# A change to a kernel

A Trainium2 kernel in raw Bass. Each change is traced through the code before it is run; then its result is given, and at the end why.

## The inputs

The reference program's inputs, by name, type and shape:

~~~text
r_dense_features: float32 [2048, 128]
ids: int32 [2048, 26]
tbl_0: float32 [1250, 128]
tbl_1: float32 [1250, 128]
tbl_2: float32 [1000, 128]
tbl_3: float32 [125000, 128]
tbl_4: float32 [12500, 128]
tbl_5: float32 [1000, 128]
tbl_6: float32 [1250, 128]
tbl_7: float32 [1250, 128]
tbl_8: float32 [12500, 128]
tbl_9: float32 [1250, 128]
tbl_10: float32 [1000, 128]
tbl_11: float32 [1250, 128]
tbl_12: float32 [1000, 128]
tbl_13: float32 [1000, 128]
tbl_14: float32 [1000, 128]
tbl_15: float32 [1000, 128]
tbl_16: float32 [1250, 128]
tbl_17: float32 [1250, 128]
tbl_18: float32 [12500, 128]
tbl_19: float32 [1000, 128]
tbl_20: float32 [1250, 128]
tbl_21: float32 [12500, 128]
tbl_22: float32 [1250, 128]
tbl_23: float32 [1000, 128]
tbl_24: float32 [12500, 128]
tbl_25: float32 [1000, 128]
W_top1: float32 [607, 512]
b_top1: float32 [512]
W_top2: float32 [512, 256]
b_top2: float32 [256]
W_top3: float32 [256, 1]
~~~

## The kernel

This version passes the check below.

~~~python
from contextlib import ExitStack
import concourse.bass as bass
from concourse import mybir
F32 = mybir.dt.float32
F32R = mybir.dt.float32r
I32 = mybir.dt.int32
U32 = mybir.dt.uint32
ALU = mybir.AluOpType
ACT = mybir.ActivationFunctionType
P = 128
LOOKUP_TABLES = [2, 5, 10, 12, 13, 14, 15, 19]
ROWS = 45
def build(nc, aps, out):
    ids = aps["ids"]
    B, NTAB = ids.shape
    D = aps["r_dense_features"].shape[1]
    assert D == P
    F = NTAB + 1
    NA = F - 1
    H1 = aps["W_top1"].shape[1]
    H2 = aps["W_top2"].shape[1]
    PAIRS = F * (F - 1) // 2
    TILE = P
    T = 4
    RS = T * TILE
    HALF = RS // 2
    NB = B // RS
    NTILE = B // TILE
    NL = len(LOOKUP_TABLES)
    GATHER_TABLES = [f for f in range(NTAB) if f not in LOOKUP_TABLES]
    NG = len(GATHER_TABLES)
    VP = 125
    KT = aps[f"tbl_{LOOKUP_TABLES[0]}"].shape[0] // VP
    assert all(aps[f"tbl_{f}"].shape[0] == VP * KT for f in LOOKUP_TABLES)
    VP16 = VP // 16 * 16
    CH = 2
    KC = KT // CH
    QUAD = 4
    QW = 32
    NI = HALF // QUAD
    GROUPS_STEP = 8
    STEPS = NI // GROUPS_STEP
    TSTEPS = STEPS // 2
    PER_BANK = 4
    K_PAIR = [(k, min(P, PAIRS - k)) for k in range(0, PAIRS, P)]
    KX = len(K_PAIR)
    NU = 4
    COUPLES_OF = [range(NA // 2 * b // NU, NA // 2 * (b + 1) // NU) for b in range(NU)]
    assert max(len(c) for c in COUPLES_OF) <= 4
    PAIR0 = [F * a - a * (a + 1) // 2 for a in range(F)]
    FEAT = [0] + [f + 1 for f in GATHER_TABLES]
    XGROUPS = [list(range(g, min(g + 4, len(FEAT)))) for g in range(0, len(FEAT), 4)]
    NX = len(XGROUPS)
    RING = 3
    WARM_UP = 16
    assert (NL, NX, TSTEPS, H1 // P, H2 // P) == (8, 5, 4, 4, 2)
    def stages():
        def rows(r, t, *groups):
            for g in groups:
                yield "rows", r, t, g
        def layer(stage, H, *blocks):
            for n in blocks:
                yield stage, H // 2, H % 2, n
        every = range(NX)
        for r in range(NB):
            A, B = 2 * r - 2, 2 * r - 1
            yield "lookup", r, 0, 0
            if r:
                yield from layer("layer2", A, 0, 1)
            yield "lookup", r, 1, 0
            if r:
                yield from layer("layer3", A, 0)
                yield from layer("unblock", B, *range(NU))
            yield "lookup", r, 2, 0
            yield "lookup", r, 3, 0
            if r:
                yield from layer("pairs", B, *range(len(K_PAIR)))
            yield "lookup", r, 4, 0
            if r:
                yield from layer("layer1", B, 0, 1)
            yield "lookup", r, 5, 0
            if r:
                yield from layer("layer1", B, 2, 3)
            yield from rows(r, 0, *every)
            yield "lookup", r, 6, 0
            if r:
                yield from layer("layer2", B, 0, 1)
            yield "lookup", r, 7, 0
            if r:
                yield from layer("layer3", B, 0)
            yield from rows(r, 1, 0)
            for s in range(TSTEPS):
                yield "products", r, 0, s
                if s < 3:
                    yield from rows(r, 1, s + 1)
            yield from rows(r, 1, 4)
            for s in range(TSTEPS):
                yield "products", r, 1, s
                yield from rows(r, 2, s)
            yield from rows(r, 2, 4)
            A, B = 2 * r, 2 * r + 1
            yield from layer("unblock", A, *range(NU))
            if r < NB - 1:
                for s in range(TSTEPS):
                    yield "products", r, 2, s
                    if s == 2:
                        yield from layer("pairs", A, *range(len(K_PAIR)))
                    yield from rows(r, 3, s)
                yield from rows(r, 3, 4)
                for s in range(TSTEPS):
                    yield "products", r, 3, s
                    yield from layer("layer1", A, s)
            else:
                for s in range(TSTEPS):
                    yield "products", r, 2, s
                    if s == 2:
                        yield from layer("pairs", A, *range(len(K_PAIR)))
                yield from layer("layer1", A, *range(H1 // P))
                yield from layer("layer2", A, 0, 1)
                yield from layer("layer3", A, 0)
                yield from rows(r, 3, *every)
                for s in range(TSTEPS):
                    yield "products", r, 3, s
                yield from layer("unblock", B, *range(NU))
                yield from layer("pairs", B, *range(len(K_PAIR)))
                yield from layer("layer1", B, *range(H1 // P))
                yield from layer("layer2", B, 0, 1)
                yield from layer("layer3", B, 0)
    RING_STAGES = ("rows", "lookup", "unblock", "pairs", "layer1", "layer2", "layer3")
    USE = {}
    for stage in stages():
        if stage[0] in RING_STAGES:
            USE[stage] = len(USE)
    def filled(*stage):
        return USE[stage] + 1
    with ExitStack() as ctx:
        def sb(name, shape, dt=F32):
            return ctx.enter_context(nc.sbuf_tensor(name, shape, dt))
        def sem(name):
            return ctx.enter_context(nc.semaphore(name))
        ident = sb("ident", [P, P])
        ids_all = sb("ids_all", [P, NTILE, NTAB], I32)
        ids_round_i = sb("ids_round_i", [NTAB, RS], I32)
        ids_round = sb("ids_round", [NTAB, RS], F32R)
        pick = sb("pick", [NTAB, NTAB], F32R)
        vrow_i = sb("vrow_i", [VP, KT], I32)
        vrow = sb("vrow", [VP, KT])
        table_hi = sb("table_hi", [VP, NL, KT, D], F32R)
        table_lo = sb("table_lo", [VP, NL, KT, D], F32R)
        onehot = sb("onehot", [VP, CH, KC, RS], F32R)
        rows = sb("rows", [P, ROWS, D])
        dense = sb("dense", [P, 2, D])
        XT = sb("xt", [D, RS, QW])
        A = sb("A", [P, NA, NI])
        pairs = sb("pairs", [NI, QUAD, PAIRS])
        x = sb("x", [P, KX, HALF])
        h1 = sb("h1", [P, H1 // P, HALF])
        h2 = sb("h2", [P, H2 // P, HALF])
        w1 = sb("w1", [P, 1 + KX, H1])
        w2 = sb("w2", [P, H1 // P, H2])
        w3 = sb("w3", [P, H2 // P])
        b1 = sb("b1", [P, H1 // P])
        b2 = sb("b2", [P, H2 // P])
        early_a = A[:].rearrange("p a g -> p (a g)")
        y_row = pairs[0:1].rearrange("p j x -> p (j x)")[:, 0:HALF]
        W = KT * D
        h1_flat, w1_flat, w2_flat = (t[:].rearrange("p k s -> p (k s)") for t in (h1, w1, w2))
        assert ROWS - 2 * NG >= KT
        late_rows = rows[:, 2 * NG:2 * NG + KT, :].rearrange("p k d -> p (k d)")
        raw_places = [h1_flat[:, 0:W], early_a[:, 0:W], w1_flat[:, 0:W], w1_flat[:, W:2 * W], w2_flat[:, 0:W], late_rows]
        NRAW = len(raw_places)
        raw = [raw_places[m % NRAW][0:VP].rearrange("p (k d) -> p k d", k=KT) for m in range(NL)]
        w1_again = w2_flat[:, 0:H1]
        ring = ctx.enter_context(nc.psum_tensor("ring", [P, RING, 512], F32))
        idb = ctx.enter_context(nc.psum_tensor("idb", [P, RS], F32))
        gram = ctx.enter_context(nc.psum_tensor("gram", [P, 2, 2, 512], F32))
        ids_landed = sem("ids_landed")
        ids_round_landed = sem("ids_round_landed")
        ids_round_ready = sem("ids_round_ready")
        pick_ready = sem("pick_ready")
        idb_ready = sem("idb_ready")
        rows_landed = [sem(f"rows_landed{q}") for q in range(3)]
        dense_landed = [sem(f"dense_landed{q}") for q in range(2)]
        raw_landed = [sem(f"raw_landed{m}") for m in range(NL)]
        w1_landed = sem("w1_landed")
        weights_landed = sem("weights_landed")
        const_ready = sem("const_ready")
        vrow_ready = sem("vrow_ready")
        pads_cleared = sem("pads_cleared")
        hi_ready = sem("hi_ready")
        lo_ready = sem("lo_ready")
        w1_ready = sem("w1_ready")
        onehot_ready = sem("onehot_ready")
        first_chunk_used = sem("first_chunk_used")
        ring_filled = sem("ring_filled")
        ring_emptied = sem("ring_emptied")
        gram_ready = sem("gram_ready")
        gram_act = sem("gram_act")
        gram_dve = sem("gram_dve")
        y_stored = sem("y_stored")
        block = ctx.enter_context(nc.Block())
        def xt_features(t):
            return XT[:, t * TILE:(t + 1) * TILE, :].rearrange("d s f -> d f s")
        def dense_of(h):
            return XT[:, h * HALF:(h + 1) * HALF, 0].rearrange("d (i j) -> d j i", j=QUAD)
        def product_views(t, s, j):
            g0 = (t % 2 * TSTEPS + s) * GROUPS_STEP
            dst = A[QW * j:QW * (j + 1), :, g0:g0 + GROUPS_STEP].rearrange("b a (u g) -> b u g a", g=PER_BANK)
            src = gram[QW * j:QW * (j + 1), s % 2, :, 0:PER_BANK * QUAD * NA].rearrange(
                "b u (g x) -> b u g x", g=PER_BANK)[:, :, :, NA * j:NA * (j + 1)]
            return dst, src
        def step_index(r, t, s):
            return (r * T + t) * TSTEPS + s
        @block.sync
        def _(sp):
            def load_ids_round(r):
                if r:
                    sp.wait_ge(ids_round_ready, r)
                sp.dma_start(ids_round_i[:], aps["ids_t"][:, r * RS:(r + 1) * RS]).then_inc(ids_round_landed, 16)
            def load_raw(m):
                if m >= NRAW:
                    sp.wait_ge(lo_ready, m - NRAW + 1)
                src = aps[f"tbl_{LOOKUP_TABLES[m]}"].rearrange("(p k) d -> p k d", k=KT)
                for part in (slice(0, VP16), slice(VP16, VP)):
                    sp.dma_start(raw[m][part], src[part]).then_inc(raw_landed[m], 16)
            def load_dense(k):
                if k >= 2:
                    sp.wait_ge(ring_filled, filled("rows", (k - 2) // T, (k - 2) % T, 0))
                sp.dma_start(dense[:, k % 2], aps["r_dense_features"][k * TILE:(k + 1) * TILE, :]).then_inc(
                    dense_landed[k % 2], 16)
            sp.dma_start(ids_all[:], ids.rearrange("(t p) f -> p t f", p=P)).then_inc(ids_landed, 16)
            load_ids_round(0)
            for m in range(NL):
                load_raw(m)
                if m == 3:
                    load_dense(0)
            load_dense(1)
            load_ids_round(1)
            W1, W2 = aps["W_top1"], aps["W_top2"]
            sp.wait_ge(lo_ready, NL)
            sp.dma_start(w1[:, 0], W1[0:D, :]).then_inc(w1_landed, 16)
            sp.dma_start(w1_again, W1[D + PAIRS:2 * D + PAIRS, :]).then_inc(w1_landed, 16)
            for k, (k0, w) in enumerate(K_PAIR):
                sp.dma_start(w1[0:w, 1 + k], W1[D + k0:D + k0 + w, :]).then_inc(weights_landed, 16)
            with nc.allow_non_contiguous_dma(reason="biases and W3: a few hundred single values, once"):
                sp.dma_start(w3[:], aps["W_top3"].rearrange("(k p) o -> p (k o)", p=P)).then_inc(weights_landed, 16)
                sp.dma_start(b1[:], aps["b_top1"].rearrange("(n p) -> p n", p=P)).then_inc(weights_landed, 16)
                sp.dma_start(b2[:], aps["b_top2"].rearrange("(n p) -> p n", p=P)).then_inc(weights_landed, 16)
            sp.wait_ge(w1_ready, 1)
            sp.dma_start(w2[:], W2.rearrange("(k p) n -> p k n", p=P)).then_inc(weights_landed, 16)
            for k in range(2, NTILE):
                load_dense(k)
                if k % T == 2 and 1 < k // T + 1 < NB:
                    load_ids_round(k // T + 1)
        @block.gpsimd
        def _(pool):
            def gathers(k):
                for g, f in enumerate(GATHER_TABLES):
                    i = k * NG + g
                    if i >= ROWS and (g == 0 or group_of(i - ROWS) != group_of(i - ROWS - 1) or i == ROWS):
                        pool.wait_ge(ring_filled, filled("rows", *group_of(i - ROWS)))
                    if i == 2 * NG:
                        pool.wait_ge(lo_ready, NRAW)
                    pool.indirect_dma_start(
                        rows[:, i % ROWS, :], None, aps[f"tbl_{f}"],
                        bass.IndirectOffsetOnAxis(ap=ids_all[:, k, f:f + 1].bitcast(U32), axis=0),
                    ).then_inc(rows_landed[k % 3], 16)
            def group_of(i):
                k, g = divmod(i, NG)
                return k // T, k % T, (1 + g) // 4
            pool.iota(vrow_i[:], pattern=[[1, KT]], base=0, channel_multiplier=KT).then_inc(const_ready, 1)
            pool.memset(ident[:], 0.0).then_inc(const_ready, 1)
            pool.wait_ge(const_ready, 2)
            pool.affine_select(out=ident[:], in_=ident[:], compare_op=ALU.not_equal, fill=1.0, base=0,
                               pattern=[[-1, P]], channel_multiplier=1).then_inc(const_ready, 1)
            pool.wait_ge(ids_landed, 16)
            for k in range(NTILE):
                gathers(k)
        @block.tensor
        def _(pe):
            def claim(*stage):
                n = USE[stage]
                if n >= RING:
                    pe.wait_ge(ring_emptied, n - RING + 1)
                return ring[:, n % RING, :]
            def spread_ids(r, m):
                u = r * NL + m
                if m == 0:
                    pe.wait_ge(ids_round_ready, r + 1)
                if u:
                    pe.wait_ge(onehot_ready, CH * u)
                f = LOOKUP_TABLES[m]
                pe.matmul(idb[:], pick[:, f:f + 1].to_broadcast([NTAB, P]), ids_round[:], start=True,
                          stop=True).then_inc(idb_ready, 1)
            def lookup(r, m):
                ps = claim("lookup", r, m, 0)
                u = r * NL + m
                if r == 0:
                    pe.wait_ge(lo_ready, m + 1)
                for c in range(CH):
                    pe.wait_ge(onehot_ready, CH * u + c + 1)
                    for k in range(KC):
                        for part in (table_hi, table_lo):
                            last = pe.matmul(ps, part[:, m, c * KC + k, :], onehot[:, c, k, :],
                                             start=(c == 0 and k == 0 and part is table_hi),
                                             stop=(c == CH - 1 and k == KC - 1 and part is table_lo))
                        if c == CH - 1 and k == 0 and m + 1 < NL:
                            spread_ids(r, m + 1)
                    last.then_inc(first_chunk_used if c == 0 else ring_filled, 1)
            def transpose_rows(r, t, g):
                k = r * T + t
                if g == 0:
                    pe.wait_ge(dense_landed[k % 2], 16 * (k // 2 + 1))
                    pe.wait_ge(rows_landed[k % 3], 16 * NG * (k // 3 + 1))
                ps = claim("rows", r, t, g)
                for i, row in enumerate(XGROUPS[g]):
                    src = rows[:, (k * NG + row - 1) % ROWS, :] if row else dense[:, k % 2, :]
                    last = pe.transpose(ps[:, i * P:(i + 1) * P], src, ident[:])
                last.then_inc(ring_filled, 1)
            def products(r, t, s):
                n = step_index(r, t, s)
                if s == 0:
                    pe.wait_ge(ring_emptied, max(filled("rows", r, t, NX - 1), filled("lookup", r, NL - 1, 0)))
                if n >= 2:
                    pe.wait_ge(gram_act, n - 1)
                    pe.wait_ge(gram_dve, n - 1)
                for g in range(GROUPS_STEP):
                    col = (g % PER_BANK) * QUAD * NA
                    s0 = t * TILE + (s * GROUPS_STEP + g) * QUAD
                    four = XT[:, s0:s0 + QUAD, :].rearrange("d j f -> d (j f)")
                    last = pe.matmul(gram[:, s % 2, g // PER_BANK, col:col + QUAD * NA], four, XT[:, s0:s0 + QUAD, 0:NA],
                                     start=True, stop=True)
                last.then_inc(gram_ready, 1)
            def unblock(r, h, b):
                if b == 0:
                    n = step_index(r, 2 * h + 1, TSTEPS - 1) + 1
                    pe.wait_ge(gram_act, n)
                    pe.wait_ge(gram_dve, n)
                ps = claim("unblock", r, h, b)
                for i, u in enumerate(COUPLES_OF[b]):
                    couple = A[:, 2 * u:2 * u + 2, :].rearrange("p a g -> p (a g)")
                    last = pe.transpose(ps[:, i * P:(i + 1) * P], couple, ident[:])
                last.then_inc(ring_filled, 1)
            def transpose_pairs(r, h, k):
                if k == 0:
                    pe.wait_ge(ring_emptied, filled("unblock", r, h, NU - 1))
                k0, w = K_PAIR[k]
                ps = claim("pairs", r, h, k)
                for j in range(QUAD):
                    last = pe.transpose(ps[0:w, j * NI:(j + 1) * NI], pairs[:, j, k0:k0 + w], ident[0:NI, 0:NI])
                last.then_inc(ring_filled, 1)
            def layer1(r, h, n):
                if n == 0:
                    if r + h == 0:
                        pe.wait_ge(w1_ready, 1)
                        pe.wait_ge(weights_landed, 16 * N_WEIGHTS)
                    pe.wait_ge(ring_emptied, filled("pairs", r, h, len(K_PAIR) - 1))
                ps = claim("layer1", r, h, n)[:, 0:HALF]
                pe.matmul(ps.rearrange("p (j i) -> p j i", j=QUAD), w1[:, 0, n * P:(n + 1) * P], dense_of(h),
                          start=True, stop=False)
                for k, (k0, w) in enumerate(K_PAIR):
                    last = pe.matmul(ps, w1[0:w, 1 + k, n * P:(n + 1) * P], x[0:w, k, :], start=False, stop=(k == KX - 1))
                last.then_inc(ring_filled, 1)
            def layer2(r, h, n):
                if n == 0:
                    pe.wait_ge(ring_emptied, filled("layer1", r, h, H1 // P - 1))
                ps = claim("layer2", r, h, n)
                for k in range(H1 // P):
                    last = pe.matmul(ps[:, 0:HALF], w2[:, k, n * P:(n + 1) * P], h1[:, k, :], start=(k == 0),
                                     stop=(k == H1 // P - 1))
                last.then_inc(ring_filled, 1)
            def layer3(r, h):
                pe.wait_ge(ring_emptied, filled("layer2", r, h, H2 // P - 1))
                ps = claim("layer3", r, h, 0)
                for k in range(H2 // P):
                    last = pe.matmul(ps[0:1, 0:HALF], w3[:, k:k + 1], h2[:, k, :], start=(k == 0),
                                     stop=(k == H2 // P - 1))
                last.then_inc(ring_filled, 1)
            pe.wait_ge(const_ready, 3)
            for _ in range(WARM_UP):
                pe.transpose(gram[:, 0, 0, 0:P], ident[:], ident[:])
            pe.wait_ge(pads_cleared, 1)
            pe.wait_ge(pick_ready, 1)
            spread_ids(0, 0)
            for stage, r, a, n in stages():
                if stage == "products" and a == 2 and n == 0 and r + 1 < NB:
                    spread_ids(r + 1, 0)
                if stage == "lookup":
                    lookup(r, a)
                elif stage == "rows":
                    transpose_rows(r, a, n)
                elif stage == "products":
                    products(r, a, n)
                elif stage == "unblock":
                    unblock(r, a, n)
                elif stage == "pairs":
                    transpose_pairs(r, a, n)
                elif stage == "layer1":
                    layer1(r, a, n)
                elif stage == "layer2":
                    layer2(r, a, n)
                elif stage == "layer3":
                    layer3(r, a)
        @block.scalar
        def _(act):
            def bank(*stage):
                act.wait_ge(ring_filled, filled(*stage))
                return ring[:, USE[stage] % RING, :]
            def upper_part(m):
                act.wait_ge(raw_landed[m], 32)
                act.copy(table_hi[:, m], raw[m]).then_inc(hi_ready, 1)
            def store_lookup(r, m):
                f = LOOKUP_TABLES[m] + 1
                ps = bank("lookup", r, m, 0)
                act.copy(XT[:, :, f], ps).then_inc(ring_emptied, 1)
            def runs(slots):
                i = 0
                while i < len(slots):
                    n = 1
                    while i + n < len(slots) and slots[i + n] - slots[i + n - 1] == slots[min(i + 1, len(slots) - 1)] - slots[i]:
                        n += 1
                    yield i, slots[i], (slots[i + 1] - slots[i] if n > 1 else 1), n
                    i += n
            def store_rows(r, t, g):
                ps = bank("rows", r, t, g)
                for i, f0, step, n in runs([FEAT[row] for row in XGROUPS[g]]):
                    last = act.copy(xt_features(t)[:, f0:f0 + step * (n - 1) + 1:step],
                                    ps[:, i * P:(i + n) * P].rearrange("d (f s) -> d f s", f=n))
                last.then_inc(ring_emptied, 1)
            def store_products(r, t, s):
                act.wait_ge(gram_ready, step_index(r, t, s) + 1)
                act.copy(*product_views(t, s, 3)).then_inc(gram_act, 1)
            def store_unblocked(r, h, b):
                if b == 0 and 2 * r + h:
                    act.wait_ge(y_stored, 16 * (2 * r + h))
                ps = bank("unblock", r, h, b)
                for i, u in enumerate(COUPLES_OF[b]):
                    for a, p0 in ((2 * u, 0), (2 * u + 1, NI)):
                        n = NA - a
                        blk = ps[p0:p0 + NI, i * P:(i + 1) * P].rearrange("p (j b) -> p j b", j=QUAD)
                        last = act.copy(pairs[:, :, PAIR0[a]:PAIR0[a] + n], blk[:, :, a + 1:F])
                last.then_inc(ring_emptied, 1)
            def store_pairs(r, h, k):
                w = K_PAIR[k][1]
                ps = bank("pairs", r, h, k)
                act.copy(x[0:w, k, :], ps[0:w, 0:HALF]).then_inc(ring_emptied, 1)
            def store_layer(stage, r, h, n, h_next, bias):
                ps = bank(stage, r, h, n)
                act.activation(h_next[:, n, :], ps[:, 0:HALF], ACT.Relu, bias=bias[:, n:n + 1]).then_inc(ring_emptied, 1)
            def store_y(r, h):
                ps = bank("layer3", r, h, 0)
                act.copy(y_row.rearrange("o (i j) -> o j i", j=QUAD),
                         ps[0:1, 0:HALF].rearrange("o (j i) -> o j i", j=QUAD)).then_inc(ring_emptied, 1)
                act.wait_ge(ring_emptied, filled("layer3", r, h, 0))
                first = r * RS + h * HALF
                act.dma_start(out[first:first + HALF, :].rearrange("s o -> o s"), y_row).then_inc(y_stored, 16)
            act.wait_ge(const_ready, 3)
            act.copy(x[:, 0, 0:P], ident[:])
            act.wait_ge(pads_cleared, 1)
            upper_part(0)
            upper_part(1)
            for stage, r, a, n in stages():
                if stage == "lookup":
                    if r == 0 and a + 2 < NL:
                        upper_part(a + 2)
                    store_lookup(r, a)
                elif stage == "rows":
                    store_rows(r, a, n)
                elif stage == "products":
                    store_products(r, a, n)
                elif stage == "unblock":
                    store_unblocked(r, a, n)
                elif stage == "pairs":
                    store_pairs(r, a, n)
                elif stage == "layer1":
                    store_layer(stage, r, a, n, h1, b1)
                elif stage == "layer2":
                    store_layer(stage, r, a, n, h2, b2)
                elif stage == "layer3":
                    store_y(r, a)
            act.wait_ge(y_stored, 16 * 2 * NB)
        @block.vector
        def _(dve):
            def lower_part(m):
                dve.wait_ge(hi_ready, m + 1)
                dve.tensor_tensor(table_lo[:, m], raw[m], table_hi[:, m].bitcast(F32), ALU.subtract).then_inc(lo_ready, 1)
            def one_hot(r, m, chunks=range(CH)):
                u = r * NL + m
                dve.wait_ge(idb_ready, u + 1)
                for c in chunks:
                    if u:
                        if c == 0:
                            dve.wait_ge(first_chunk_used, u)
                        else:
                            dve.wait_ge(ring_filled, filled("lookup", (u - 1) // NL, (u - 1) % NL, 0))
                    dve.tensor_tensor(onehot[:, c], idb[0:VP].unsqueeze(1).to_broadcast([VP, KC, RS]),
                                      vrow[:, c * KC:(c + 1) * KC].unsqueeze(2).to_broadcast([VP, KC, RS]),
                                      ALU.is_equal).then_inc(onehot_ready, 1)
            def ids_of_round(r):
                dve.wait_ge(ids_round_landed, 16 * (r + 1))
                if r:
                    dve.wait_ge(idb_ready, NL * r)
                dve.tensor_copy(ids_round[:], ids_round_i[:]).then_inc(ids_round_ready, 1)
            def store_products(r, t, s):
                dve.wait_ge(gram_ready, step_index(r, t, s) + 1)
                dve.tensor_copy(*product_views(t, s, 0))
                dve.tensor_copy(*product_views(t, s, 1))
                dve.tensor_copy(*product_views(t, s, 2)).then_inc(gram_dve, 1)
            dve.memset(XT[:, :, F:QW], 0.0).then_inc(pads_cleared, 1)
            dve.wait_ge(const_ready, 1)
            dve.tensor_copy(vrow[:], vrow_i[:]).then_inc(vrow_ready, 1)
            dve.wait_ge(const_ready, 3)
            dve.tensor_copy(pick[:], ident[0:NTAB, 0:NTAB]).then_inc(pick_ready, 1)
            ids_of_round(0)
            dve.wait_ge(vrow_ready, 1)
            one_hot(0, 0)
            lower_part(0)
            for stage, r, a, n in stages():
                if stage == "lookup" and a + 1 < NL:
                    if r == 0:
                        lower_part(a + 1)
                    one_hot(r, a + 1)
                elif stage == "lookup" and r == 0:
                    dve.wait_ge(w1_landed, 32)
                    dve.tensor_tensor(w1[:, 0], w1[:, 0], w1_again, ALU.add).then_inc(w1_ready, 1)
                    ids_of_round(1)
                elif stage == "lookup" and r + 1 < NB:
                    ids_of_round(r + 1)
                elif stage == "products":
                    store_products(r, a, n)
                    if r + 1 < NB and a >= 2 and n == 1:
                        one_hot(r + 1, 0, [a - 2])
N_WEIGHTS = 7
_OUTS = [((2048, 1), 'float32')]
_INS = (["r_dense_features", "ids"] + [f"tbl_{i}" for i in range(26)]
        + ["W_top1", "b_top1", "W_top2", "b_top2", "W_top3"])
def kernel(**inputs):
    import numpy as np
    import concourse.bacc as bacc
    from concourse import mybir as mb
    from concourse.bass_utils import run_bass_kernel_spmd
    nc = bacc.Bacc("TRN2", target_bir_lowering=False, num_devices=1)
    arrays, aps = {}, {}
    laid_out = {name: inputs[name] for name in _INS}
    laid_out["ids_t"] = np.asarray(inputs["ids"]).T
    for name in laid_out:
        a = np.ascontiguousarray(laid_out[name])
        arrays[f"in_{name}"] = a
        aps[name] = nc.dram_tensor(f"in_{name}", a.shape, mb.dt.from_np(a.dtype), kind="ExternalInput").ap()
    shape, dtype = _OUTS[0]
    out = nc.dram_tensor("out_y", shape, mb.dt.from_np(np.dtype(dtype)), kind="ExternalOutput").ap()
    build(nc, aps, out)
    r = run_bass_kernel_spmd(nc, [arrays], core_ids=[0])
    return r.results[0]["out_y"]
~~~

## The check

Each version is built for the chip and then run in the instruction-level simulator with its race detector on. The run must end, and the outputs must be finite and agree with the reference within bounds. A version can fail by a data race, a semaphore race, a deadlock, NaN or inf, wrong values, a read of memory that it has not written, or a refusal by the build. The simulator fills memory that was never written with NaN and refuses most reads of bytes that still belong to an earlier tile.

## Change 1, to the kernel above

~~~diff
--- before.py
+++ after.py
@@ -9,7 +9,10 @@
 ACT = mybir.ActivationFunctionType
 P = 128
 LOOKUP_TABLES = [2, 5, 10, 12, 13, 14, 15, 19]
-ROWS = 45
+ROWS = 33
+GROUP = 6
+START_US = 0.0
+GATHER_US = 1.27
 def build(nc, aps, out):
     ids = aps["ids"]
     B, NTAB = ids.shape
@@ -48,8 +51,7 @@
     COUPLES_OF = [range(NA // 2 * b // NU, NA // 2 * (b + 1) // NU) for b in range(NU)]
     assert max(len(c) for c in COUPLES_OF) <= 4
     PAIR0 = [F * a - a * (a + 1) // 2 for a in range(F)]
-    FEAT = [0] + [f + 1 for f in GATHER_TABLES]
-    XGROUPS = [list(range(g, min(g + 4, len(FEAT)))) for g in range(0, len(FEAT), 4)]
+    XGROUPS = [list(range(g, min(g + 4, NG + 1))) for g in range(0, NG + 1, 4)]
     NX = len(XGROUPS)
     RING = 3
     WARM_UP = 16
@@ -58,81 +60,89 @@
         def rows(r, t, *groups):
             for g in groups:
                 yield "rows", r, t, g
-        def layer(stage, H, *blocks):
+        def layer(stage, r, h, *blocks):
             for n in blocks:
-                yield stage, H // 2, H % 2, n
-        every = range(NX)
+                yield stage, r, h, n
         for r in range(NB):
-            A, B = 2 * r - 2, 2 * r - 1
-            yield "lookup", r, 0, 0
-            if r:
-                yield from layer("layer2", A, 0, 1)
-            yield "lookup", r, 1, 0
-            if r:
-                yield from layer("layer3", A, 0)
-                yield from layer("unblock", B, *range(NU))
-            yield "lookup", r, 2, 0
-            yield "lookup", r, 3, 0
-            if r:
-                yield from layer("pairs", B, *range(len(K_PAIR)))
-            yield "lookup", r, 4, 0
-            if r:
-                yield from layer("layer1", B, 0, 1)
-            yield "lookup", r, 5, 0
-            if r:
-                yield from layer("layer1", B, 2, 3)
-            yield from rows(r, 0, *every)
-            yield "lookup", r, 6, 0
-            if r:
-                yield from layer("layer2", B, 0, 1)
-            yield "lookup", r, 7, 0
-            if r:
-                yield from layer("layer3", B, 0)
+            first, last = r == 0, r == NB - 1
+            q = r - 1
+            for m in range(NL):
+                yield "lookup", r, m, 0
+                if not first:
+                    if m in (0, 1):
+                        yield from layer("layer2", q, 0, m)
+                    if m == 2:
+                        yield from layer("layer3", q, 0, 0)
+                    if m in (2, 3):
+                        yield from layer("unblock", q, 1, 2 * m - 4, 2 * m - 3)
+                    if m == 4:
+                        yield from layer("pairs", q, 1, 0, 1, 2)
+                    if m in (5, 6):
+                        yield from layer("layer1", q, 1, m - 5)
+                if m in (5, 6):
+                    yield from rows(r, 0, m - 5)
+            yield from rows(r, 0, 2)
+            if not first:
+                yield from layer("layer1", q, 1, 2)
+            yield from rows(r, 0, 3, 4)
+            if not first:
+                yield from layer("layer1", q, 1, 3)
             yield from rows(r, 1, 0)
             for s in range(TSTEPS):
                 yield "products", r, 0, s
-                if s < 3:
-                    yield from rows(r, 1, s + 1)
-            yield from rows(r, 1, 4)
+                yield from rows(r, 1, s + 1)
+            if not first:
+                yield from layer("layer2", q, 1, 0)
             for s in range(TSTEPS):
                 yield "products", r, 1, s
                 yield from rows(r, 2, s)
             yield from rows(r, 2, 4)
-            A, B = 2 * r, 2 * r + 1
-            yield from layer("unblock", A, *range(NU))
-            if r < NB - 1:
-                for s in range(TSTEPS):
-                    yield "products", r, 2, s
-                    if s == 2:
-                        yield from layer("pairs", A, *range(len(K_PAIR)))
-                    yield from rows(r, 3, s)
-                yield from rows(r, 3, 4)
-                for s in range(TSTEPS):
-                    yield "products", r, 3, s
-                    yield from layer("layer1", A, s)
-            else:
-                for s in range(TSTEPS):
-                    yield "products", r, 2, s
-                    if s == 2:
-                        yield from layer("pairs", A, *range(len(K_PAIR)))
-                yield from layer("layer1", A, *range(H1 // P))
-                yield from layer("layer2", A, 0, 1)
-                yield from layer("layer3", A, 0)
-                yield from rows(r, 3, *every)
-                for s in range(TSTEPS):
-                    yield "products", r, 3, s
-                yield from layer("unblock", B, *range(NU))
-                yield from layer("pairs", B, *range(len(K_PAIR)))
-                yield from layer("layer1", B, *range(H1 // P))
-                yield from layer("layer2", B, 0, 1)
-                yield from layer("layer3", B, 0)
+            if not first:
+                yield from layer("layer2", q, 1, 1)
+            for s in range(TSTEPS):
+                yield "products", r, 2, s
+                yield from rows(r, 3, s)
+                yield from layer("unblock", r, 0, s)
+            yield from rows(r, 3, 4)
+            if not first:
+                yield from layer("layer3", q, 1, 0)
+            for s in range(TSTEPS):
+                yield "products", r, 3, s
+                if s == 0:
+                    yield from layer("pairs", r, 0, 0, 1, 2)
+                else:
+                    yield from layer("layer1", r, 0, s - 1)
+            yield from layer("layer1", r, 0, 3)
+            if last:
+                yield from layer("unblock", r, 1, 0)
+                yield from layer("layer2", r, 0, 0)
+                yield from layer("unblock", r, 1, 1, 2)
+                yield from layer("layer2", r, 0, 1)
+                yield from layer("unblock", r, 1, 3)
+                yield from layer("layer3", r, 0, 0)
+                yield from layer("pairs", r, 1, 0, 1, 2)
+                yield from layer("layer1", r, 1, 0, 1, 2, 3)
+                yield from layer("layer2", r, 1, 0, 1)
+                yield from layer("layer3", r, 1, 0)
     RING_STAGES = ("rows", "lookup", "unblock", "pairs", "layer1", "layer2", "layer3")
+    ABOUT = {"rows": 0.44, "lookup": 4.1, "unblock": 0.4, "pairs": 0.25, "layer1": 1.75, "layer2": 1.75, "layer3": 0.9,
+             "products": 1.8}
     USE = {}
+    REACHED = []
+    now = 12.0
     for stage in stages():
+        now += ABOUT[stage[0]]
         if stage[0] in RING_STAGES:
             USE[stage] = len(USE)
+            REACHED.append(now)
     def filled(*stage):
         return USE[stage] + 1
+    def emptied(*stage):
+        return USE[stage] % RING, USE[stage] // RING + 1
+    def filled_by(us):
+        return sum(t <= us for t in REACHED)
+    def on_vector(r, h, b):
+        return b % 2 == 1 and (h == 0 or r == NB - 1)
     with ExitStack() as ctx:
         def sb(name, shape, dt=F32):
             return ctx.enter_context(nc.sbuf_tensor(name, shape, dt))
@@ -140,7 +150,6 @@
             return ctx.enter_context(nc.semaphore(name))
         ident = sb("ident", [P, P])
         ids_all = sb("ids_all", [P, NTILE, NTAB], I32)
-        ids_round_i = sb("ids_round_i", [NTAB, RS], I32)
         ids_round = sb("ids_round", [NTAB, RS], F32R)
         pick = sb("pick", [NTAB, NTAB], F32R)
         vrow_i = sb("vrow_i", [VP, KT], I32)
@@ -151,8 +160,9 @@
         rows = sb("rows", [P, ROWS, D])
         dense = sb("dense", [P, 2, D])
         XT = sb("xt", [D, RS, QW])
-        A = sb("A", [P, NA, NI])
-        pairs = sb("pairs", [NI, QUAD, PAIRS])
+        A = sb("A", [P, 2, NA, NI])
+        pairs_and_more = sb("pairs_and_more", [NI + NTAB, QUAD, PAIRS])
+        x_dense = sb("x_dense", [P, 2, HALF])
         x = sb("x", [P, KX, HALF])
         h1 = sb("h1", [P, H1 // P, HALF])
         h2 = sb("h2", [P, H2 // P, HALF])
@@ -161,13 +171,15 @@
         w3 = sb("w3", [P, H2 // P])
         b1 = sb("b1", [P, H1 // P])
         b2 = sb("b2", [P, H2 // P])
-        early_a = A[:].rearrange("p a g -> p (a g)")
-        y_row = pairs[0:1].rearrange("p j x -> p (j x)")[:, 0:HALF]
+        early_a = A[:].rearrange("p h a g -> p (h a g)")
+        pairs = pairs_and_more[0:NI]
+        beside_pairs = pairs_and_more[NI:].rearrange("p j x -> p (j x)")
+        ids_round_i = beside_pairs[:, 0:RS].bitcast(I32)
+        y_row = beside_pairs[0:1, RS:RS + HALF]
         W = KT * D
         h1_flat, w1_flat, w2_flat = (t[:].rearrange("p k s -> p (k s)") for t in (h1, w1, w2))
-        assert ROWS - 2 * NG >= KT
-        late_rows = rows[:, 2 * NG:2 * NG + KT, :].rearrange("p k d -> p (k d)")
-        raw_places = [h1_flat[:, 0:W], early_a[:, 0:W], w1_flat[:, 0:W], w1_flat[:, W:2 * W], w2_flat[:, 0:W], late_rows]
+        raw_places = [h1_flat[:, 0:W], early_a[:, 0:W], early_a[:, W:2 * W], early_a[:, 2 * W:3 * W], w1_flat[:, 0:W],
+                      w1_flat[:, W:2 * W], w2_flat[:, 0:W]]
         NRAW = len(raw_places)
         raw = [raw_places[m % NRAW][0:VP].rearrange("p (k d) -> p k d", k=KT) for m in range(NL)]
         w1_again = w2_flat[:, 0:H1]
@@ -193,7 +205,7 @@
         onehot_ready = sem("onehot_ready")
         first_chunk_used = sem("first_chunk_used")
         ring_filled = sem("ring_filled")
-        ring_emptied = sem("ring_emptied")
+        ring_emptied = [sem(f"ring_emptied{q}") for q in range(RING)]
         gram_ready = sem("gram_ready")
         gram_act = sem("gram_act")
         gram_dve = sem("gram_dve")
@@ -201,14 +213,17 @@
         block = ctx.enter_context(nc.Block())
         def xt_features(t):
             return XT[:, t * TILE:(t + 1) * TILE, :].rearrange("d s f -> d f s")
-        def dense_of(h):
-            return XT[:, h * HALF:(h + 1) * HALF, 0].rearrange("d (i j) -> d j i", j=QUAD)
         def product_views(t, s, j):
             g0 = (t % 2 * TSTEPS + s) * GROUPS_STEP
-            dst = A[QW * j:QW * (j + 1), :, g0:g0 + GROUPS_STEP].rearrange("b a (u g) -> b u g a", g=PER_BANK)
+            dst = A[QW * j:QW * (j + 1), t // 2, :, g0:g0 + GROUPS_STEP].rearrange("b a (u g) -> b u g a", g=PER_BANK)
             src = gram[QW * j:QW * (j + 1), s % 2, :, 0:PER_BANK * QUAD * NA].rearrange(
                 "b u (g x) -> b u g x", g=PER_BANK)[:, :, :, NA * j:NA * (j + 1)]
             return dst, src
+        def unblocked_views(b, ps):
+            for i, u in enumerate(COUPLES_OF[b]):
+                for a, p0 in ((2 * u, 0), (2 * u + 1, NI)):
+                    blk = ps[p0:p0 + NI, i * P:(i + 1) * P].rearrange("p (j b) -> p j b", j=QUAD)
+                    yield pairs[:, :, PAIR0[a]:PAIR0[a] + NA - a], blk[:, :, a + 1:F]
         def step_index(r, t, s):
             return (r * T + t) * TSTEPS + s
         @block.sync
@@ -216,7 +231,7 @@
             def load_ids_round(r):
                 if r:
                     sp.wait_ge(ids_round_ready, r)
-                sp.dma_start(ids_round_i[:], aps["ids_t"][:, r * RS:(r + 1) * RS]).then_inc(ids_round_landed, 16)
+                sp.dma_start(ids_round_i, aps["ids_t"][:, r * RS:(r + 1) * RS]).then_inc(ids_round_landed, 16)
             def load_raw(m):
                 if m >= NRAW:
                     sp.wait_ge(lo_ready, m - NRAW + 1)
@@ -254,17 +269,26 @@
                     load_ids_round(k // T + 1)
         @block.gpsimd
         def _(pool):
+            def lower_part(m):
+                pool.wait_ge(hi_ready, m + 1)
+                pool.tensor_tensor(table_lo[:, m], raw[m], table_hi[:, m].bitcast(F32), ALU.subtract).then_inc(lo_ready, 1)
             def gathers(k):
                 for g, f in enumerate(GATHER_TABLES):
                     i = k * NG + g
-                    if i >= ROWS and (g == 0 or group_of(i - ROWS) != group_of(i - ROWS - 1) or i == ROWS):
+                    if i >= ROWS and (g == 0 or group_of(i - ROWS) != group_of(i - ROWS - 1)):
                         pool.wait_ge(ring_filled, filled("rows", *group_of(i - ROWS)))
-                    if i == 2 * NG:
-                        pool.wait_ge(lo_ready, NRAW)
+                    if i % GROUP == 0 and progress_for(i, k) > 0:
+                        pool.wait_ge(ring_filled, progress_for(i, k))
                     pool.indirect_dma_start(
                         rows[:, i % ROWS, :], None, aps[f"tbl_{f}"],
                         bass.IndirectOffsetOnAxis(ap=ids_all[:, k, f:f + 1].bitcast(U32), axis=0),
                     ).then_inc(rows_landed[k % 3], 16)
+                    if i % 2 == 1 and i // 2 < NL:
+                        lower_part(i // 2)
+            def progress_for(i, k):
+                if k == 0:
+                    return 0
+                return min(filled_by(START_US + GATHER_US * i), USE["rows", (k - 1) // T, (k - 1) % T, 0])
             def group_of(i):
                 k, g = divmod(i, NG)
                 return k // T, k % T, (1 + g) // 4
@@ -281,8 +305,11 @@
             def claim(*stage):
                 n = USE[stage]
                 if n >= RING:
-                    pe.wait_ge(ring_emptied, n - RING + 1)
+                    pe.wait_ge(ring_emptied[n % RING], n // RING)
                 return ring[:, n % RING, :]
+            def wait_emptied(*stage):
+                place, count = emptied(*stage)
+                pe.wait_ge(ring_emptied[place], count)
             def spread_ids(r, m):
                 u = r * NL + m
                 if m == 0:
@@ -320,7 +347,7 @@
             def products(r, t, s):
                 n = step_index(r, t, s)
                 if s == 0:
-                    pe.wait_ge(ring_emptied, max(filled("rows", r, t, NX - 1), filled("lookup", r, NL - 1, 0)))
+                    wait_emptied("rows", r, t, NX - 1)
                 if n >= 2:
                     pe.wait_ge(gram_act, n - 1)
                     pe.wait_ge(gram_dve, n - 1)
@@ -338,12 +365,13 @@
                     pe.wait_ge(gram_dve, n)
                 ps = claim("unblock", r, h, b)
                 for i, u in enumerate(COUPLES_OF[b]):
-                    couple = A[:, 2 * u:2 * u + 2, :].rearrange("p a g -> p (a g)")
+                    couple = A[:, h, 2 * u:2 * u + 2, :].rearrange("p a g -> p (a g)")
                     last = pe.transpose(ps[:, i * P:(i + 1) * P], couple, ident[:])
                 last.then_inc(ring_filled, 1)
             def transpose_pairs(r, h, k):
                 if k == 0:
-                    pe.wait_ge(ring_emptied, filled("unblock", r, h, NU - 1))
+                    wait_emptied("unblock", r, h, NU - 2)
+                    wait_emptied("unblock", r, h, NU - 1)
                 k0, w = K_PAIR[k]
                 ps = claim("pairs", r, h, k)
                 for j in range(QUAD):
@@ -354,23 +382,22 @@
                     if r + h == 0:
                         pe.wait_ge(w1_ready, 1)
                         pe.wait_ge(weights_landed, 16 * N_WEIGHTS)
-                    pe.wait_ge(ring_emptied, filled("pairs", r, h, len(K_PAIR) - 1))
+                    wait_emptied("pairs", r, h, len(K_PAIR) - 1)
                 ps = claim("layer1", r, h, n)[:, 0:HALF]
-                pe.matmul(ps.rearrange("p (j i) -> p j i", j=QUAD), w1[:, 0, n * P:(n + 1) * P], dense_of(h),
-                          start=True, stop=False)
+                pe.matmul(ps, w1[:, 0, n * P:(n + 1) * P], x_dense[:, h, :], start=True, stop=False)
                 for k, (k0, w) in enumerate(K_PAIR):
                     last = pe.matmul(ps, w1[0:w, 1 + k, n * P:(n + 1) * P], x[0:w, k, :], start=False, stop=(k == KX - 1))
                 last.then_inc(ring_filled, 1)
             def layer2(r, h, n):
                 if n == 0:
-                    pe.wait_ge(ring_emptied, filled("layer1", r, h, H1 // P - 1))
+                    wait_emptied("layer1", r, h, H1 // P - 1)
                 ps = claim("layer2", r, h, n)
                 for k in range(H1 // P):
                     last = pe.matmul(ps[:, 0:HALF], w2[:, k, n * P:(n + 1) * P], h1[:, k, :], start=(k == 0),
                                      stop=(k == H1 // P - 1))
                 last.then_inc(ring_filled, 1)
             def layer3(r, h):
-                pe.wait_ge(ring_emptied, filled("layer2", r, h, H2 // P - 1))
+                wait_emptied("layer2", r, h, H2 // P - 1)
                 ps = claim("layer3", r, h, 0)
                 for k in range(H2 // P):
                     last = pe.matmul(ps[0:1, 0:HALF], w3[:, k:k + 1], h2[:, k, :], start=(k == 0),
@@ -410,48 +437,43 @@
                 act.wait_ge(raw_landed[m], 32)
                 act.copy(table_hi[:, m], raw[m]).then_inc(hi_ready, 1)
             def store_lookup(r, m):
-                f = LOOKUP_TABLES[m] + 1
                 ps = bank("lookup", r, m, 0)
-                act.copy(XT[:, :, f], ps).then_inc(ring_emptied, 1)
-            def runs(slots):
-                i = 0
-                while i < len(slots):
-                    n = 1
-                    while i + n < len(slots) and slots[i + n] - slots[i + n - 1] == slots[min(i + 1, len(slots) - 1)] - slots[i]:
-                        n += 1
-                    yield i, slots[i], (slots[i + 1] - slots[i] if n > 1 else 1), n
-                    i += n
+                act.copy(XT[:, :, 1 + NG + m], ps).then_inc(ring_emptied[emptied("lookup", r, m, 0)[0]], 1)
             def store_rows(r, t, g):
                 ps = bank("rows", r, t, g)
-                for i, f0, step, n in runs([FEAT[row] for row in XGROUPS[g]]):
-                    last = act.copy(xt_features(t)[:, f0:f0 + step * (n - 1) + 1:step],
-                                    ps[:, i * P:(i + n) * P].rearrange("d (f s) -> d f s", f=n))
-                last.then_inc(ring_emptied, 1)
+                f0, n = XGROUPS[g][0], len(XGROUPS[g])
+                if g == 0:
+                    half = x_dense[:, t // 2].rearrange("d (j i) -> d j i", j=QUAD)
+                    act.copy(half[:, :, t % 2 * (NI // 2):(t % 2 + 1) * (NI // 2)],
+                             ps[:, 0:P].rearrange("d (i j) -> d j i", j=QUAD))
+                act.copy(xt_features(t)[:, f0:f0 + n], ps[:, 0:n * P].rearrange("d (f s) -> d f s", f=n)).then_inc(
+                    ring_emptied[emptied("rows", r, t, g)[0]], 1)
             def store_products(r, t, s):
                 act.wait_ge(gram_ready, step_index(r, t, s) + 1)
                 act.copy(*product_views(t, s, 3)).then_inc(gram_act, 1)
             def store_unblocked(r, h, b):
-                if b == 0 and 2 * r + h:
-                    act.wait_ge(y_stored, 16 * (2 * r + h))
                 ps = bank("unblock", r, h, b)
-                for i, u in enumerate(COUPLES_OF[b]):
-                    for a, p0 in ((2 * u, 0), (2 * u + 1, NI)):
-                        n = NA - a
-                        blk = ps[p0:p0 + NI, i * P:(i + 1) * P].rearrange("p (j b) -> p j b", j=QUAD)
-                        last = act.copy(pairs[:, :, PAIR0[a]:PAIR0[a] + n], blk[:, :, a + 1:F])
-                last.then_inc(ring_emptied, 1)
+                for dst, src in unblocked_views(b, ps):
+                    last = act.copy(dst, src)
+                last.then_inc(ring_emptied[emptied("unblock", r, h, b)[0]], 1)
             def store_pairs(r, h, k):
                 w = K_PAIR[k][1]
                 ps = bank("pairs", r, h, k)
-                act.copy(x[0:w, k, :], ps[0:w, 0:HALF]).then_inc(ring_emptied, 1)
+                act.copy(x[0:w, k, :], ps[0:w, 0:HALF]).then_inc(ring_emptied[emptied("pairs", r, h, k)[0]], 1)
             def store_layer(stage, r, h, n, h_next, bias):
                 ps = bank(stage, r, h, n)
-                act.activation(h_next[:, n, :], ps[:, 0:HALF], ACT.Relu, bias=bias[:, n:n + 1]).then_inc(ring_emptied, 1)
+                act.activation(h_next[:, n, :], ps[:, 0:HALF], ACT.Relu, bias=bias[:, n:n + 1]).then_inc(
+                    ring_emptied[emptied(stage, r, h, n)[0]], 1)
             def store_y(r, h):
+                n = 2 * r + h
                 ps = bank("layer3", r, h, 0)
+                if n:
+                    act.wait_ge(y_stored, 16 * n)
                 act.copy(y_row.rearrange("o (i j) -> o j i", j=QUAD),
-                         ps[0:1, 0:HALF].rearrange("o (j i) -> o j i", j=QUAD)).then_inc(ring_emptied, 1)
-                act.wait_ge(ring_emptied, filled("layer3", r, h, 0))
+                         ps[0:1, 0:HALF].rearrange("o (j i) -> o j i", j=QUAD)).then_inc(
+                    ring_emptied[emptied("layer3", r, h, 0)[0]], 1)
+                place, count = emptied("layer3", r, h, 0)
+                act.wait_ge(ring_emptied[place], count)
                 first = r * RS + h * HALF
                 act.dma_start(out[first:first + HALF, :].rearrange("s o -> o s"), y_row).then_inc(y_stored, 16)
             act.wait_ge(const_ready, 3)
@@ -468,7 +490,7 @@
                     store_rows(r, a, n)
                 elif stage == "products":
                     store_products(r, a, n)
-                elif stage == "unblock":
+                elif stage == "unblock" and not on_vector(r, a, n):
                     store_unblocked(r, a, n)
                 elif stage == "pairs":
                     store_pairs(r, a, n)
@@ -481,9 +503,6 @@
             act.wait_ge(y_stored, 16 * 2 * NB)
         @block.vector
         def _(dve):
-            def lower_part(m):
-                dve.wait_ge(hi_ready, m + 1)
-                dve.tensor_tensor(table_lo[:, m], raw[m], table_hi[:, m].bitcast(F32), ALU.subtract).then_inc(lo_ready, 1)
             def one_hot(r, m, chunks=range(CH)):
                 u = r * NL + m
                 dve.wait_ge(idb_ready, u + 1)
@@ -500,12 +519,18 @@
                 dve.wait_ge(ids_round_landed, 16 * (r + 1))
                 if r:
                     dve.wait_ge(idb_ready, NL * r)
-                dve.tensor_copy(ids_round[:], ids_round_i[:]).then_inc(ids_round_ready, 1)
+                dve.tensor_copy(ids_round[:], ids_round_i).then_inc(ids_round_ready, 1)
             def store_products(r, t, s):
                 dve.wait_ge(gram_ready, step_index(r, t, s) + 1)
                 dve.tensor_copy(*product_views(t, s, 0))
                 dve.tensor_copy(*product_views(t, s, 1))
                 dve.tensor_copy(*product_views(t, s, 2)).then_inc(gram_dve, 1)
+            def store_unblocked(r, h, b):
+                dve.wait_ge(ring_filled, filled("unblock", r, h, b))
+                place, _ = emptied("unblock", r, h, b)
+                for dst, src in unblocked_views(b, ring[:, place, :]):
+                    last = dve.tensor_copy(dst, src)
+                last.then_inc(ring_emptied[place], 1)
             dve.memset(XT[:, :, F:QW], 0.0).then_inc(pads_cleared, 1)
             dve.wait_ge(const_ready, 1)
             dve.tensor_copy(vrow[:], vrow_i[:]).then_inc(vrow_ready, 1)
@@ -514,11 +539,8 @@
             ids_of_round(0)
             dve.wait_ge(vrow_ready, 1)
             one_hot(0, 0)
-            lower_part(0)
             for stage, r, a, n in stages():
                 if stage == "lookup" and a + 1 < NL:
-                    if r == 0:
-                        lower_part(a + 1)
                     one_hot(r, a + 1)
                 elif stage == "lookup" and r == 0:
                     dve.wait_ge(w1_landed, 32)
@@ -526,6 +548,8 @@
                     ids_of_round(1)
                 elif stage == "lookup" and r + 1 < NB:
                     ids_of_round(r + 1)
+                elif stage == "unblock" and on_vector(r, a, n):
+                    store_unblocked(r, a, n)
                 elif stage == "products":
                     store_products(r, a, n)
                     if r + 1 < NB and a >= 2 and n == 1:
@@ -534,6 +558,13 @@
 _OUTS = [((2048, 1), 'float32')]
 _INS = (["r_dense_features", "ids"] + [f"tbl_{i}" for i in range(26)]
         + ["W_top1", "b_top1", "W_top2", "b_top2", "W_top3"])
+def w1_order():
+    ntab, d = 26, P
+    nf = ntab + 1
+    feature_of = [0] + [f + 1 for f in range(ntab) if f not in LOOKUP_TABLES] + [f + 1 for f in LOOKUP_TABLES]
+    row_of = {ab: d + i for i, ab in enumerate((a, b) for a in range(nf) for b in range(a + 1, nf))}
+    pair_rows = [row_of[tuple(sorted((feature_of[a], feature_of[b])))] for a in range(nf) for b in range(a + 1, nf)]
+    return list(range(d)) + pair_rows + list(range(d + len(pair_rows), 2 * d + len(pair_rows)))
 def kernel(**inputs):
     import numpy as np
     import concourse.bacc as bacc
@@ -543,6 +574,7 @@
     arrays, aps = {}, {}
     laid_out = {name: inputs[name] for name in _INS}
     laid_out["ids_t"] = np.asarray(inputs["ids"]).T
+    laid_out["W_top1"] = np.asarray(inputs["W_top1"])[w1_order()]
     for name in laid_out:
         a = np.ascontiguousarray(laid_out[name])
         arrays[f"in_{name}"] = a
~~~

### Trace

1. Hunks in order.
- `ROWS` 45→33; new GROUP, START_US, GATHER_US (rows ring in SBUF, gather pacing).
- XT columns: feature order becomes dense, 18 gathered, 8 looked up; XGROUPS counts rows of NG+1=19.
- `stages()` is rewritten; new ABOUT, REACHED, `emptied`, `filled_by`, `on_vector`.
- `ids_round_i` and `y_row` become views of `pairs_and_more` partitions 32 up; A gains a half axis; x_dense is new.
- raw_places: seven, three in A; late_rows is gone.
- ring_emptied becomes three semaphores, one per bank.
- lower_part moves from the Vector engine to gpsimd, placed between gathers.
- PE waits are reworded per bank; layer1 reads x_dense.
- Scalar: store_rows writes x_dense too; store_unblocked is shared with Vector; the y wait moves to store_y.
- Host: W_top1 rows are permuted.

2. Shapes. NTAB=26, F=27, NA=26, PAIRS=351, NB=4, NTILE=16, NG=18, NI=64, HALF=256, KX=3. KT: the name VP=125 with KC=KT/2; W=KT*128. h1 has 4*256=1024 floats, so W≤1024 and KT≤8. A holds 2*26*64=3328 floats; 3W=3072 for KT=8 fits. w1 is 4*512=2048=2W, w2 is 4*256=1024.

3. Space, per partition in floats for KT=8. ident 128, ids_all 416, ids_round 512, pick 26, vrow pair 16, tables 2*8192=16384, onehot 8*512=4096, rows 33*128=4224, dense 256, XT 512*32=16384, A 3328, pairs 4*351=1404, x_dense 512, x 768, h1 1024, h2 512, w1 2048, w2 1024, w3/b1/b2 2+4+2. Sum: 128+416+512+26+16=1098; +16384=17482; +4096=21578; +4224=25802; +256=26058; +16384=42442; +3328=45770; +1404=47174; +512=47686; +768=48454; +1024=49478; +512=49990; +2048=52038; +1024=53062; +8=53070. Times 4 is 212,280 bytes; about 212,800 are usable. It fits by about 550 bytes, before padding. Small tensors rounded to 32 bytes: pick 104→128, vrow_i and vrow 32 each, w3 8→32, b1 16→32, b2 8→32: about 88 more, still under. The old total: rows +12*128=1536, A −1664, x_dense −512, ids_round_i +512: 53070−128=52942. Growth is 512 bytes. Space closes.

4. Partitions. `pairs_and_more` has 64+26=90 partitions; `pairs_and_more[NI:]` starts at 64. ids_round_i width 512, y_row 512..768 of 1404, partition 64 alone. dve copy reads start 64, writes ids_round start 0; one input. Scalar writes y_row at partition 64 from PSUM partition 0: start quadrants differ between input and output, which the pre-change unblock copies (p0=64 to 0) also do. y_row and ids_round_i are disjoint columns, and pairs sits on partitions 0..63. No overlap.

5. Ring counts. claim(n) waits bank n%3 for n//3, i.e. all earlier uses of that bank were emptied. Increments on one bank come from Scalar or Vector, but the next use of the bank needs the previous emptied, so increments on a bank are ordered through PE. The wait value is met only by the n//3-th increment. `emptied` returns USE//3+1. That form is sound even with two emptiers. Each stage increments the bank semaphore once: store_lookup, store_rows (last copy), unblocked on either engine, pairs, layers, y. Closed.

6. Order implied by old waits. The old single counter covered everything earlier. products s==0 now waits only for `rows,r,t,NX-1`. All lookups and earlier rows are Scalar stores in stage order; the Scalar engine is FIFO and the last row copy comes after them. Does completion of a later Scalar instruction cover earlier ones? ScalarE is strict FIFO per the PSUM page, and the old code also increments only on `last`. For t=0, rows 4 follows lookup 7 in stages(): rows(r,0,2), then 3,4 after the lookups. Yes. For t=1: rows(1,s+1) through s=3 gives group 4, before `products r,1`. For t=2: rows 0..3 in the t=1 loop, then 4. For t=3: s 0..3 then 4. Good.

7. transpose_pairs waits unblock NU-2 and NU-1. With h=0, b=1,3 on Vector and 0,2 on Scalar: each engine's last one is covered. h=1, r<3: all on Scalar; fine. r=3: as h=0. x written by store_pairs: layer1 waits pairs 2; x overwritten by a next half's pairs before layer1 readers done? pairs(r,1) store waits ring_filled of that pairs use, PE in order, after layer1(r,0,3) in stages. Yes: layer1(r,0,3) ends round r, pairs(q,1) comes at m=4. Then layer1(q,1,3) before pairs(r,0). Fine.

8. pairs WAR: unblocked stores of the next half write pairs after transpose_pairs of the previous half; store waits ring_filled of the later unblock, and PE is in order. unblock(r,0,s) begins in products t=2, after pairs(q,1) at m=4. Good. unblock(q,1) at m=2 after pairs(r,0). Good. WAW between Vector writing pairs for h=0 and Scalar for h=1: PE reads lie between them. Same-half Vector and Scalar writes hit different columns: couples own rows a, disjoint ranges PAIR0[a]. a=26 is never written; NA-a≥1 up to a=25. blk columns: `(j b)` with b=128/4=32 columns, a+1:27. ok.

9. A halves. Products of t=0,1 go to A[:,0], t=2,3 to A[:,1]. unblock(r,0,0) waits n=step_index(r,1,3)+1=16r+8 on gram_act and gram_dve. It is placed after products(r,2,0) and rows(3,0). Vector's program: products store (2,0), then unblock(0,1) at s=1 after products(2,1), in the same order; no cycle, since PE products(2,2) waits gram_dve ≥ n-1, which precedes. A[:,0] overwritten at round r+1 t=0: unblock(r,0) finished long before on PE. A[:,1] overwritten at r+1, t=2: unblock(r,1) at m=2,3 of r+1. Unblock(q,1,0) waits 16q+16, all done. PE product (r+1,2,..) later than it. Good. The couple view `A[:, h, 2u:2u+2, :]` merges contiguous 128. couples: 13, blocks 0..3,3..6,6..9,9..13.

10. x_dense. Written by rows group 0 of t: half t//2. Tile t's samples s=4i+j, i in 0..31; placed at j*64+(t%2)*32+i. layer1 uses columns (j i) as unblocked pairs do. Output is consistent. WAR: rows(r+1,0,0) at m=5 writes x_dense[:,0], while layer1(r,0,3) was issued at end of round r: earlier on PE. rows(r,2,0) writes x_dense[:,1]; layer1(q,1,3) is issued before rows(r,1,0). The Scalar store waits for later ring_filled. Good. RAW: layer1(r,0) waits pairs, stored after rows on Scalar. x_dense[:,0] for t=1: rows(r,1,0) earlier. Good.

XT WAR matters: rows(r+1,0,0) writes XT while products(r,3) still reads? Products precede on PE; fine. Lookup store of r+1 writes XT[:,:,19+m] on all 512 samples, including tile 3; PE lookup after products(r,3,3). Fine.

11. h1: layer1(r,0,*) writes h1 during products t=3 of r; layer2(q,1) reads are at earlier. layer1(r,0,3), layer2(r,0,0/1) at m=0,1 of r+1; layer1(q,1,0) at m=5. Last round: layer2(r,0,1) precedes layer1(r,1). Layer2(q,1,1) precedes layer1(r,0,0). h2: layer3 reads before next layer2 stores: layer3(q,1) after rows(3,4) of r; layer2(r,0) in r+1. Good. Last: layer3(r,0) before layer2(r,1). layer2 n==0 waits layer1's 3. Fine; layer3 waits layer2's 1.

12. y_row: `act.wait_ge(y_stored, 16*n)` before the copy; layer3 order is (0,0),(0,1),(1,0),... n counts DMA issues. y order in stages: layer3(r,0) at m=2 of r+1, (r,1) after rows(3,4) of r+1, then (r+1,0). Matches n.

13. raw places: seven, m=7 reuses h1 after lo_ready≥1. lo_ready now from gpsimd. raw in A: cleared by products writes; when? products(0,0,0) store needs lookups, needing lo_ready ≥8. w1 load waits lo_ready NL; w1_again in w2. Is hi (Scalar) read of raw done? lo waits hi. h1 raw fine. x initial copy unaffected; ring copies fine. GpSimd subtract: reads raw F32 and table_hi F32R bitcast, writes F32R, SBUF only. Engine legality: tensor_tensor exists on GpSimd; starts 0.

Consecutive increments on lo_ready in order on one engine, each core own partitions, semaphore on completion. A lower_part is preceded by DMAs only.

14. Gather deadlock check. lower_part(m) after i=1,3,...,15, all in k=0 (i<18). Before i=15 no progress wait gates: progress_for k=0 returns 0. Good. i=18,24,30 with k=1: progress ≤ USE["rows",0,0,0]. PE's rows(0,0,0) needs rows_landed[0]≥288: gathers of k=0 only. At i≥33: waits group_of(i-33). k=1: i=33→i-33=0, group rows(0,0,0). condition: g==0 or group change; i=33, g=15: group_of(0) vs group_of(-1): divmod(-1,18)=(-1,17): k//T=-1, differs, so the wait happens. filled("rows",0,0,0). But k=1 gathers i=33..35 need rows(0,0,0) filled, which needs only k=0. Then rows(0,1,0) comes after rows(0,0,4). Good. k=2: i=36..53, i-33=3..20: to k=1 rows g: group_of(18..20)=(1, g=0..2) → (1+0)//4=0, so rows(0,1,0) filled. Needs k=1 landed only. i−33 ≤ 18k+17−33 = 18(k−1)+2: within tile k−1, group 0. No cycle. progress for k≤USE[rows k-1 group 0], i.e. up to the stage before it. Fine.

Source row reuse: gather i overwrites slot i%33, the row i-33 read by transposes in group; g+1 grouping matches XGROUPS (row=g+1, group row//4). Within a gap the group is unchanged so an earlier wait in the same or previous iteration covers. At k start g==0 waits too. Good.

15. rows_landed[k%3] counting: three semaphores. Tile k+3 increments on the same semaphore while the PE wait for tile k is pending? gathers k+3 first wait for rows of tile k+2-ish group 0 filled: for i=18(k+3), i-33=18(k+1)+3: tile k+1, group (1+3)//4=1; PE thus passed tile k's wait. Ordered. Good. Dense semaphores unchanged: load_dense(k) waits rows(k-2) group 0 filled.

ring_filled waits by gpsimd for intermediate values: PE increments only. Monotone.

16. SP load_ids_round(r): waits ids_round_ready ≥ r, the Vector copy of ids r-1 done. Round 1's load in SP order precedes lo_ready NL wait; ids_round_ready 1 from Vector early. ids_of_round(1) after w1 add: fine. Load at k%4==2 with k//4+1 = 2,3: waits ids_round_ready 2: Vector at round 1 lookup 7... ids_of_round(2) is called at lookup r=1,a=7 needing load 2: load waits ready≥2, made at r=0 lookup 7. k=6: load_dense(6) needs rows(1,0,0) filled (k-2=4), at m=5 of round 1; then ids load 2. ids_of_round(2) on Vector at round-1 lookup 7, waits landed 48: fine; PE proceeds to rows meanwhile. k=10: rows of tile 8=(2,0). Same.

17. Vector order vs PE. Vector unblock(r,0,1) store sits after one_hot(r+1,0,[0]) at products(2,1). one_hot needs idb_ready from spread_ids(r+1,0), issued at products(2,0); and the chunk-used waits: past lookups. spread_ids needs ids_round_ready r+2−1=r+1+1, done at lookup 7. onehot_ready CH*u: u=8(r+1): all previous one_hots done. Good. chunk 1 at products(3,1). PE at round r+1 uses later. Then one_hot(r+1,1) after lookup(r+1,0). Fine. In stage order Vector for unblock waits ring_filled filled(...) ; race of ring bank read against PE's next use: claim waits emptied on that bank. Good.

18. Vector early: pads_cleared `XT[:, :, F:QW]` unchanged. Vector one_hot in round 0: earlier each lower_part but the first stood right before it; now independent. Scalar upper_part(a+2): raw_landed. m=7 load waits lo_ready 1; no cycle: lower_part(0) after gather 1, after ids_landed and const. w1 addition waits w1_landed 32, SP waits lo_ready 8, fine. But weights: w2 is overwritten after w1_ready. OK. Layer1 first at round 0, products t=3; waits w1_ready and weights.

19. on_vector uses `r == NB - 1`; h==0 or last. Cross-semaphore fine. Bank conflicts: ring banks distinct; gram banks 4, idb 1, ring 3: 8 total. Vector unblock and Scalar read one ring bank only in turn: `claim` waits for its `ring_emptied` before PE makes the fill that the next reader waits for.

20. W_top1 order: feature_of maps slot to old feature; pair (a,b) unordered row. `pair_rows` length 351. Last 128 rows D+PAIRS kept. `NX=len(XGROUPS)`=5. aps["r_dense..."] fine. KX unaffected. USE of stages: assure each stage is yielded: rows(r,0,0..4), yes; layer2(q,0,0/1), layer3(q,0), layer1(q,1,0..3), layer2(q,1,·), layer3(q,1); last round covers r=3. unblock(q,1) via m 2,3: 0,1,2,3. `stages` uses NB etc.; `filled_by` int. fine.

x[:,0] pad: x rows of pairs 2 (95 rows) use w. fine.

21. layer2(q,0,0) at m=0 waits layer1(q,0,3) emptied. unblock(q,1,0) waits gram. Fine. Unblocked A rows: a slot j b with b=32 partition rows; all written.

22. Weighing: no fault appears. Riskiest are gpsimd's lower_part writes to table_lo and the shared bank emptying; `pe.wait_ge(lo_ready, m + 1)` and `pe.wait_ge(ring_emptied[n % RING], n // RING)` close them. Residual doubt: space margin of about 460 bytes and the per-bank waits. The forecast is a pass.

Verdict before the run: it passes the check (chance of passing: 80 in 100).

### Result

The version passed the check.

## Why change 1 passed

A near version deadlocked:

~~~text
DeadlockException: Deadlock detected!
simulate(): machine quiescent with 29 timeline(s) still parked — deadlock:
  core 0 I-1419: parked on SemWait { wait: SyncWait { sync_type: semaphore, id: 107, ant_name: Some("rows_landed2"), wait_mode: sem_ge_imm, wait_value: Some(288), wait_reg: None }, receive_overhead_ns: 12 }
  core 0 I-299: parked on SemWait { wait: SyncWait { sync_type: semaphore, id: 128, ant_name: Some("ring_filled"), wait_mode: sem_ge_imm, wait_value: Some(20), wait_reg: None }, receive_overhead_ns: 8 }
[cut]
~~~

From that version to this one:

~~~diff
--- before.py
+++ after.py
@@ -278,6 +278,6 @@
                     if i >= ROWS and (g == 0 or group_of(i - ROWS) != group_of(i - ROWS - 1)):
                         pool.wait_ge(ring_filled, filled("rows", *group_of(i - ROWS)))
-                    if i % GROUP == 0 and filled_by(START_US + GATHER_US * i) > 0:
-                        pool.wait_ge(ring_filled, filled_by(START_US + GATHER_US * i))
+                    if i % GROUP == 0 and progress_for(i, k) > 0:
+                        pool.wait_ge(ring_filled, progress_for(i, k))
                     pool.indirect_dma_start(
                         rows[:, i % ROWS, :], None, aps[f"tbl_{f}"],
@@ -286,4 +286,8 @@
                     if i % 2 == 1 and i // 2 < NL:
                         lower_part(i // 2)
+            def progress_for(i, k):
+                if k == 0:
+                    return 0
+                return min(filled_by(START_US + GATHER_US * i), USE["rows", (k - 1) // T, (k - 1) % T, 0])
             def group_of(i):
                 k, g = divmod(i, NG)
~~~

The pacing waits on the Pool queue could most easily have closed a cycle. `min(filled_by(START_US + GATHER_US * i), USE["rows", (k - 1) // T, (k - 1) % T, 0])` caps each at the fills before the previous tile's first row stage. Those fills need only tiles up to k−2, whose gathers stand earlier in the queue.

The near version lacked the cap. PE was parked on rows_landed2 ≥ 288, that is 16·18 for tile 2; the Pool was parked on ring_filled ≥ 20. In round 0, rows(0,2,0) is use 18 and rows(0,2,1) use 19, so count 20 needs tile 2 landed. Adding up `ABOUT` from 12.0 puts the twentieth fill at 60.88, and gather i=48 estimates 48·1.27 = 60.96, so it waited for 20 while gathers 48 to 53 of tile 2 were still behind it. The message names neither engine; that these are PE and the Pool, and that i=48 issued the wait, is worked out from the code. With the cap, tile 2 waits for at most USE["rows", 0, 1, 0] = 13.

The reuse wait is bounded too: for tile k, i−33 reaches at most 18(k−1)+2, row group 0 of tile k−1. The deciding rule, that a queue must not wait for progress needing its own later instructions, comes from the code and the message.

On a chip. No chip run of this version is shown, and a pass in the simulator leaves that open.

The trace in hindsight. The forecast was right. Step 14 decided it, bounding both the slot-reuse wait and the progress wait; step 22 ranks other accesses as riskiest.

Step 8: "after pairs(r,0)" should be pairs(q,0), the earlier half. Step 13: "preceded by DMAs only" is false: iota, memset and affine_select come earlier on the queue, and a hi_ready wait stands directly before. Step 17: "r+2−1=r+1+1" is false; the wait for spread_ids(r+1, 0) is r+2. Step 1: "partitions 32 up" is false; `pairs_and_more[NI:]` starts at partition 64, as step 4 says. Step 15: "tile k+2-ish group 0" is not the first slot-reuse wait of tile k+3; its own sum gives tile k+1, group 1. None changes the conclusion.

Step 3 rests on KT=8, which VP = 125 and the 1000 rows of tbl_2 give, and on 32-byte rounding, which is not printed; the pass settles that the build found space, and settles the per-bank waits in the simulator.

To carry over. When a queue that feeds gathers is paced by an estimated progress count, check for each tile that the count needs only tiles whose gathers are already ahead of the wait on that queue; a time estimate alone gives no such bound.
